# A change to a kernel

A Trainium2 kernel in raw Bass. Each change is traced through the code before it is run; then its result is given, and at the end why.

## The inputs

The reference program's inputs, by name, type and shape:

~~~text
x: float32 [8, 100, 512]
ctx_2048: float32 [8, 361, 512]
g_xattn: float32 [1]
g_ffn: float32 [1]
L0_xattn_Wq: float32 [512, 512]
L0_xattn_bq: float32 [512]
L0_xattn_Wkv: float32 [512, 1024]
L0_xattn_bkv: float32 [1024]
L0_xattn_Wp: float32 [512, 512]
L0_xattn_bp: float32 [512]
L0_ffn_Wg: float32 [16, 512]
L0_ffn_W1: float32 [16, 352, 512]
L0_ffn_W3: float32 [16, 352, 512]
L0_ffn_W2: float32 [16, 512, 352]
L0_ffn_Ws1: float32 [704, 512]
L0_ffn_Ws3: float32 [704, 512]
L0_ffn_Ws2: float32 [512, 704]
~~~

## The kernel

This version passes the check below. Parts that the changes do not touch are left out, as marked.

~~~python
import math
from contextlib import ExitStack
import concourse.bass as bass
from concourse import mybir
def gated_xattn_moe_kernel(
    nc: bass.Bass,
    x: bass.AP,
    ctx_t: bass.AP,
    g_xattn: bass.AP,
    g_ffn: bass.AP,
    wq: bass.AP,
    bq: bass.AP,
    wkv: bass.AP,
    bkv: bass.AP,
    wp: bass.AP,
    bp: bass.AP,
    wg_t: bass.AP,
    w_up: bass.AP,
    w_down: bass.AP,
    out: bass.AP,
):
    f32, bf16, i16 = mybir.dt.float32, mybir.dt.bfloat16, mybir.dt.int16
    ALU, ACT, AX = mybir.AluOpType, mybir.ActivationFunctionType, mybir.AxisListType
    P = 128
    NTOK, D = x.shape
    DC = D // P
    NKEY = ctx_t.shape[2]
    H, HD = 16, 32
    HG = P // HD
    NG = H // HG
    T = (NTOK + P - 1) // P
    TAIL = NTOK - (T - 1) * P
    KT = (NKEY + P - 1) // P
    KPAD = KT * P
    E = wg_t.shape[2]
    EX = w_up.shape[0]
    INTER = w_up.shape[2] // (2 * DC)
    IC = w_down.shape[2] // D
    IW = [min(P, INTER - P * c) for c in range(IC)]
    EG, TOPG, TOPK = 4, 2, 4
    LN_EPS = 1e-5
    QSCALE = 1.0 / math.sqrt(HD)
    LOG255 = math.log(255.0)
    BANK = 512
    BANK_SPANS = lambda banks: [(a * BANK, min(b * BANK, NKEY) - a * BANK) for a, b in zip(banks, banks[1:])]
    MAX_SPANS, MAX_BANK = BANK_SPANS([0, 2, 3, 5, 6]), [0, 2]
    EXP_SPANS, EXP_BANK = BANK_SPANS([0, 2, 4, 6]), [3, 5]
    NM, NE, OUT_BANK = len(MAX_SPANS), len(EXP_SPANS), 7
    ctx = ExitStack()
    with ctx:
        def sb(name, shape, dt):
            return ctx.enter_context(nc.sbuf_tensor(name, shape, dt))
        def sem(name):
            return ctx.enter_context(nc.semaphore(name))
        key_parts = nc.dram_tensor("key_parts", [KPAD, H * P], bf16, kind="Internal").ap()
        arena_a = sb("arena_a", [P, DC * KPAD], f32)
        arena_b = sb("arena_b", [P, 4608], f32)
        x_sb = sb("x_sb", [P, T, D], f32)
        w_qkv = sb("w_qkv", [P, 3, DC, D], f32)
        bias_rows = sb("bias_rows", [P, 3, D], f32)
        bv_col = sb("bv_col", [P, NG], f32)
        xt = sb("xt", [P, T * D], f32)
        q_t = sb("q_t", [P, H, T * P], bf16)
        v_q = sb("v_q", [P, KT, D], bf16)
# ... lines 65 to 67 left out
        proj_r = sb("proj_r", [P, 2, D], f32)
        parts = sb("parts", [P, 2, H, HG, HD], bf16)
        ident = sb("ident", [P, P], f32)
        gates = sb("gates", [P, 2], f32)
# ... lines 72 to 89 left out
        score = sb("score", [P, T, E], f32)
        tok = sb("tok", [P, T], f32)
        grp = sb("grp", [P, T, EG], f32)
        grp_rank = sb("grp_rank", [P, T, EG], f32)
        rank = sb("rank", [P, T, E], f32)
        weight = sb("weight", [P, T, EX], f32)
        before = sb("before", [P, E, E], f32)
        before_g = sb("before_g", [P, EG, EG], f32)
        ps = ctx.enter_context(nc.psum_tensor("ps", [P, 8, BANK], f32))
        ps_flat = ps[:, :, :].rearrange("p b n -> p (b n)")
        ctx_sb = arena_a[:, :].rearrange("p (k n) -> p k n", k=DC)
        def bf_view(a, cols):
            return arena_a[:, a:a + cols // 2].bitcast(bf16)
# ... lines 103 to 105 left out
        p_bf = [bf_view(half * (4 + i), KPAD) for i in range(2)]
        p_t = [bf_view(half * (6 + i), KPAD).rearrange("p (c q) -> p c q", q=P) for i in range(2)]
        UPC, DNC = 2 * DC * INTER, IC * D
        up_sb = [arena_a[:, i * (UPC + DNC):i * (UPC + DNC) + UPC].rearrange("p (w k n) -> p w k n", w=2, k=DC)
                 for i in range(2)]
        down_sb = [arena_a[:, i * (UPC + DNC) + UPC:(i + 1) * (UPC + DNC)].rearrange("p (c n) -> p c n", c=IC)
                   for i in range(2)]
        xn = arena_b[:, 0:T * D].rearrange("p (t d) -> p t d", t=T)
        v_f = arena_b[:, 0:KPAD]
        v_i = arena_b[:, KPAD:KPAD + half].bitcast(i16)
# ... lines 116 to 120 left out
        x2_t = q_f32[:, DC * T * P:2 * DC * T * P].rearrange("p (k q) -> p k q", k=DC)
        y_sb = v_q[:, :, :].rearrange("p c d -> p (c d)").bitcast(f32)[:, 0:T * D].rearrange("p (t d) -> p t d", t=T)
        wp_sb = w_qkv[:, 0, :, :]
        h_act = proj_f
        h_mul = proj_d
        h_t = proj_r
        rank_tmp = arena_b[:, 0:T * E * E].rearrange("p (t e f) -> p t e f", t=T, e=E)
        rank_eq = arena_b[:, T * E * E:2 * T * E * E].rearrange("p (t e f) -> p t e f", t=T, e=E)
        s_x, s_wq, s_wk, s_wv, s_wp, s_small = map(sem, ["x_in", "wq_in", "wk_in", "wv_in", "wp_in", "small_in"])
        s_ctx = sem("ctx_in")
        s_pad = sem("pads_zeroed")
# ... lines 132 to 135 left out
        s_tr = sem("transposes_done")
# ... lines 137 to 142 left out
        s_mid = sem("middle_part_ready")
        s_parts = sem("low_part_ready")
# ... lines 145 to 161 left out
        s_av = sem("head_output_done")
# ... lines 163 to 169 left out
        s_lg = sem("logits_done")
        s_lgc = sem("logits_centred")
        s_sc = sem("score_exps_done")
        s_w = sem("routing_weights_ready")
        s_up_in = [sem("up_weights_in_0"), sem("up_weights_in_1")]
        s_dn_in = [sem("down_weights_in_0"), sem("down_weights_in_1")]
        s_h = sem("up_products_done")
        s_silu = sem("silu_done")
        s_hm = sem("hidden_ready")
        s_htr = sem("hidden_transposes_done")
        s_ht = sem("hidden_transposed_copied")
        s_y = sem("down_product_done")
        s_ya = sem("expert_added")
        s_store = sem("output_ready")
        s_done = sem("output_stored")
        s_dve = sem("dve_chain")
        s_act = sem("act_chain")
        s_pool = sem("pool_chain")
        s_sp = sem("sp_waits_passed")
        NP = T + KT
        def spread(a, shape):
            return a.unsqueeze(2).to_broadcast(shape)
        NTILE = H * T
        UN = 2 * T
        BODIES = NTILE // UN
        EB = EX // 2
        block = ctx.enter_context(nc.Block())
        @block.sync
        def _(sp):
            sp.wait_ge(s_pad, 1)
            sp.dma_start(x_sb[:, 0:T - 1, :], x[0:(T - 1) * P, :].rearrange("(t p) d -> p t d", p=P)).then_inc(s_x, 16)
            sp.dma_start(x_sb[0:TAIL, T - 1, :], x[(T - 1) * P:NTOK, :]).then_inc(s_x, 16)
            sp.dma_start(w_qkv[:, 0, :, :], wq.rearrange("(k p) n -> p k n", p=P)).then_inc(s_wq, 16)
            sp.dma_start(bias_rows[:, 0, :], bq.unsqueeze(0).to_broadcast([P, D])).then_inc(s_small, 16)
            sp.dma_start(bias_rows[:, 1, :], bkv[0:D].unsqueeze(0).to_broadcast([P, D])).then_inc(s_small, 16)
            sp.dma_start(bias_rows[:, 2, :], bp.unsqueeze(0).to_broadcast([P, D])).then_inc(s_small, 16)
            sp.dma_start(gates[:, 0:1], g_xattn.unsqueeze(0).to_broadcast([P, 1])).then_inc(s_small, 16)
# ... lines 207 to 229 left out
            def wait_tile(sem_, value):
                sp.wait_ge(sem_, value)
                sp.sem_inc(s_sp, 1)
# ... lines 233 to 235 left out
            def transpose_p(n, k):
                wait_tile(s_conv, n - 1)
                if not isinstance(n, int) or n >= 4:
                    wait_tile(s_av, n - 3)
                sp.dma_start_transpose(p_t[k % 2], p_bf[k % 2]).then_inc(s_pt[k % 2], 16)
            def tiles(i, first, last):
                for k in range(UN):
                    n = i * UN + k
                    if not first or k >= 2:
                        transpose_p(n, k)
                    if k == 2:
                        if not first:
                            wait_tile(s_qb, NE * (i * UN))
                        load_keys(i * 2 + 1, 1)
                    if k == T + 2 and not last:
                        wait_tile(s_qb, NE * (i * UN + T))
                        load_keys(i * 2 + 2, 0)
# ... lines 253 to 258 left out
            tiles(BODIES - 1, False, True)
            for k in range(2):
                transpose_p(NTILE + k, k)
            def load_expert(e, slot):
                sp.dma_start(arena_a[:, slot * (UPC + DNC):slot * (UPC + DNC) + UPC].unsqueeze(1),
                             w_up[bass.ds(e, 1)].rearrange("e p n -> p e n")).then_inc(s_up_in[slot], 16)
                sp.dma_start(arena_a[:, slot * (UPC + DNC) + UPC:(slot + 1) * (UPC + DNC)].unsqueeze(1),
                             w_down[bass.ds(e, 1)].rearrange("e p n -> p e n")).then_inc(s_dn_in[slot], 16)
            sp.wait_ge(s_av, NTILE)
            load_expert(0, 0)
            load_expert(1, 1)
            with sp.Fori(1, EB) as b:
                for slot in range(2):
                    sp.wait_ge(s_y, (b * 2 + slot - 1) * T)
                    load_expert(b * 2 + slot, slot)
            for t in range(T):
                rows = P if t < T - 1 else TAIL
                sp.wait_ge(s_store, t + 1)
                sp.dma_start(out[t * P:t * P + rows, :], y_sb[0:rows, t, :]).then_inc(s_done, 16)
            sp.wait_ge(s_done, 16 * T)
        @block.tensor
        def _(pe):
            mm = nc.tensor.matmul
            def transpose_tokens(src, done, ready, wait_count, copied, base):
                for t in range(T):
                    pe.wait_ge(ready, wait_count(t))
# ... lines 285 to 307 left out
            NV = (NKEY + BANK - 1) // BANK
# ... lines 309 to 347 left out
            def before_tile(i, k, d):
                return (i, k - d) if k >= d else (i - 1, k - d + UN)
# ... lines 350 to 387 left out
            transpose_tokens(xn, s_tr, s_xn, lambda t: T + t + 1, s_xt, T)
            pe.wait_ge(s_xt, 2 * T)
            for t in range(T):
                for k in range(DC):
                    last = mm(ps[:, 4, t * E:(t + 1) * E], x2_t[:, k, t * P:(t + 1) * P], wg_sb[:, k, :],
                              start=(k == 0), stop=(k == DC - 1))
            last.then_inc(s_lg, 1)
            def up(b, slot, t, u):
                for w in range(2):
                    for k in range(DC):
                        last = mm(ps[:, 2 * (t % 2) + w, 0:INTER], x2_t[:, k, t * P:(t + 1) * P],
                                  up_sb[slot][:, w, k, :], start=(k == 0), stop=(k == DC - 1))
                last.then_inc(s_h, 1)
            def down(b, slot, t, u):
                pe.wait_ge(s_hm, u + 1)
                for c in range(IC):
                    last = nc.tensor.transpose(ps[0:IW[c], 4, c * P:(c + 1) * P],
                                               h_mul[:, u_par(t, slot), c * P:c * P + IW[c]], ident[:, :])
                last.then_inc(s_htr, 1)
                pe.wait_ge(s_ht, u + 1)
                for c in range(IC):
                    last = mm(ps[:, 6 + u_par(t, slot), :], h_t[0:IW[c], u_par(t, slot), c * P:(c + 1) * P],
                              down_sb[slot][0:IW[c], c, :], start=(c == 0), stop=(c == IC - 1))
                last.then_inc(s_y, 1)
            def u_par(t, slot):
                return (slot * T + t) % 2
            def experts(b, first):
                for slot in range(2):
                    pe.wait_ge(s_up_in[slot], 16 * (b + 1))
                    pe.wait_ge(s_dn_in[slot], 16 * (b + 1))
                    for t in range(T):
                        u = (b * 2 + slot) * T + t
                        if not (first and slot == 0 and t == 0):
                            pe.wait_ge(s_hm, u)
                        up(b, slot, t, u)
                        down(b, slot, t, u)
            pe.wait_ge(s_lgc, 1)
            experts(0, True)
            with pe.Fori(1, EB) as b:
                experts(b, False)
        @block.scalar
        def _(act):
            chain = [0]
            def link(ins):
                chain[0] += 1
                ins.then_inc(s_act, 1)
                act.wait_ge(s_act, chain[0])
            act.wait_ge(s_var, 1)
            nc.scalar.activation(std[:, :], std[:, :], ACT.Sqrt).then_inc(s_std, 1)
            def copy_transposed(done, count, copied, dst, scale=None):
                for t in range(T):
                    act.wait_ge(done, count + t + 1)
                    src = ps[:, t % 2, :].rearrange("p (k q) -> p k q", k=DC)
                    if scale is None:
                        last = nc.scalar.copy(dst[:, :, t * P:(t + 1) * P], src)
                    else:
                        for k in range(DC):
                            last = nc.scalar.activation(dst[:, k, t * P:(t + 1) * P], src[:, k, :], ACT.Copy,
                                                        scale=scale[:, k:k + 1])
                    last.then_inc(copied, 1)
# ... lines 448 to 461 left out
            NV = (NKEY + BANK - 1) // BANK
# ... lines 463 to 489 left out
            def tiles(i, first):
                for k in range(UN):
                    n = i * UN + k
                    exps(i, n, k)
                    if k >= 3:
                        keep_output(i, n - 3, k - 3)
                    elif not first:
                        keep_output(i - 1, n - 3, k - 3 + UN)
# ... lines 498 to 503 left out
            copy_transposed(s_otr, 0, s_ot, attn_t, v_step)
            act.wait_ge(s_var, 2)
            nc.scalar.activation(std[:, :], std[:, :], ACT.Sqrt).then_inc(s_std, 1)
            copy_transposed(s_tr, T, s_xt, x2_t)
            act.wait_ge(s_lgc, 1)
            nc.scalar.activation(score[:, :, :], logit[:, :, :], ACT.Exp).then_inc(s_sc, 1)
            def hidden(u, k):
                act.wait_ge(s_h, u + 1)
                nc.scalar.activation(h_act[:, k % 2, 0:INTER], ps[:, 2 * (k % T % 2), 0:INTER], ACT.Silu
                                     ).then_inc(s_silu, 1)
                act.wait_ge(s_htr, u + 1)
                for c in range(IC):
                    last = nc.scalar.copy(h_t[0:IW[c], k % 2, c * P:(c + 1) * P], ps[0:IW[c], 4, c * P:(c + 1) * P])
                last.then_inc(s_ht, 1)
            with act.Fori(0, EB) as b:
                for k in range(2 * T):
                    hidden(b * 2 * T + k, k)
        @block.vector
        def _(dve):
            v = nc.vector
            chain = [0]
            def link(ins):
                chain[0] += 1
                ins.then_inc(s_dve, 1)
                dve.wait_ge(s_dve, chain[0])
# ... lines 529 to 576 left out
            NV = (NKEY + BANK - 1) // BANK
# ... lines 578 to 611 left out
            def tiles(i, first, base):
                for k in range(UN):
                    n = i * UN + k
                    if k >= 2:
                        to_bf16(i, n, k - 2)
                    elif not first:
                        to_bf16(i - 1, n, k - 2 + UN)
                    maximum(i, n, k, base)
# ... lines 620 to 651 left out
            link(v.tensor_reduce(grp[:, :, :], score[:, :, :].rearrange("p t (g e) -> p t g e", g=EG), AX.X, ALU.max))
            def ranks(dst, a, n, mask, tmp, eq):
                shape = [P, T, n, n]
                other, own = a.unsqueeze(2).to_broadcast(shape), a.unsqueeze(3).to_broadcast(shape)
                v.tensor_tensor(tmp, other, own, ALU.is_gt)
                link(v.tensor_tensor(eq, other, own, ALU.is_equal))
                link(v.tensor_tensor(eq, eq, mask.unsqueeze(1).to_broadcast(shape), ALU.mult))
                link(v.tensor_tensor(tmp, tmp, eq, ALU.add))
                link(v.tensor_reduce(dst, tmp, AX.X, ALU.add))
            dve.wait_ge(s_tr, 2 * T)
            small = lambda a: arena_b[:, a:a + T * EG * EG].rearrange("p (t e f) -> p t e f", t=T, e=EG)
            dve.wait_ge(s_pool, 4)
            ranks(grp_rank[:, :, :], grp[:, :, :], EG, before_g[:, :, :], small(0), small(T * EG * EG))
            link(v.tensor_scalar(grp[:, :, :], grp_rank[:, :, :], TOPG - 0.5, None, ALU.is_lt))
            link(v.tensor_scalar(grp_rank[:, :, :], grp[:, :, :], -1.0, None, ALU.add))
            by_group = lambda a: a.rearrange("p t (g e) -> p t g e", g=EG)
# ... lines 668 to 670 left out
            link(v.tensor_tensor(by_group(logit[:, :, :]), by_group(logit[:, :, :]),
                                 grp_rank[:, :, :].unsqueeze(3).to_broadcast(gs), ALU.add))
            ranks(rank[:, :, :], logit[:, :, :], E, before[:, :, :], rank_tmp, rank_eq)
            link(v.tensor_scalar(rank[:, :, :], rank[:, :, :], TOPK - 0.5, None, ALU.is_lt))
            v.memset(weight[:, :, E:EX], 1.0)
            link(v.tensor_tensor(weight[:, :, 0:E], rank[:, :, :], score[:, :, :], ALU.mult))
            v.memset(y_sb[:, :, :], 0.0).then_inc(s_ya, 1)
            def expert_tile(b, k):
                slot, t = divmod(k, T)
                u = b * 2 * T + k
                dve.wait_ge(s_silu, u + 1)
                v.tensor_tensor(h_mul[:, k % 2, 0:INTER], ps[:, 2 * (t % 2) + 1, 0:INTER], h_act[:, k % 2, 0:INTER],
                                ALU.mult).then_inc(s_hm, 1)
                dve.wait_ge(s_y, u + 1)
                dve.wait_ge(s_ya, u + 1)
                v.scalar_tensor_tensor(y_sb[:, t, :], ps[:, 6 + k % 2, :], weight[:, t, bass.ds(b * 2 + slot, 1)],
                                       y_sb[:, t, :], ALU.mult, ALU.add).then_inc(s_ya, 1)
            with dve.Fori(0, EB) as b:
                for k in range(2 * T):
                    expert_tile(b, k)
            dve.wait_ge(s_ya, EX * T + 1)
            for t in range(T):
                v.scalar_tensor_tensor(y_sb[:, t, :], y_sb[:, t, :], gates[:, 1:2], x_sb[:, t, :],
                                       ALU.mult, ALU.add).then_inc(s_store, 1)
        @block.gpsimd
        def _(pool):
            p = nc.gpsimd
            p.memset(x_sb[:, T - 1, :], 0.0).then_inc(s_pad, 1)
            p.memset(ctx_sb[:, :, NKEY:KPAD], 0.0).then_inc(s_pool, 1)
            p.memset(ident[:, :], 0.0).then_inc(s_pool, 1)
            pool.wait_ge(s_pool, 2)
            p.affine_select(out=ident[:, :], in_=ident[:, :], compare_op=ALU.not_equal, fill=1.0, base=0,
                            pattern=[[-1, P]], channel_multiplier=1).then_inc(s_ident, 1)
            p.memset(before[:, :, :], 1.0).then_inc(s_pool, 1)
            pool.wait_ge(s_pool, 3)
            p.affine_select(out=before[:, :, :], in_=before[:, :, :], compare_op=ALU.is_gt, fill=0.0, base=0,
                            pattern=[[1, E], [-1, E]], channel_multiplier=0).then_inc(s_pool, 1)
            p.memset(before_g[:, :, :], 1.0).then_inc(s_ident, 1)
            pool.wait_ge(s_ident, 2)
            p.affine_select(out=before_g[:, :, :], in_=before_g[:, :, :], compare_op=ALU.is_gt, fill=0.0, base=0,
                            pattern=[[1, EG], [-1, EG]], channel_multiplier=0).then_inc(s_pool, 1)
            for kt in range(KT):
                j = T + kt
                b = j % 2
                heads = lambda a: a.rearrange("p (h d) -> p h d", h=H)
                pool.wait_ge(s_kd, kt + 1)
                pool.wait_ge(s_hi, kt + 1)
                p.tensor_tensor(heads(proj_r[:, b, :]), heads(proj_d[:, b, :]), parts[:, b, :, 0, :],
                                ALU.subtract).then_inc(s_rest, 1)
                pool.wait_ge(s_rest, kt + 1)
                pool.wait_ge(s_mid, kt + 1)
                p.tensor_tensor(parts[:, b, :, 2, :], heads(proj_r[:, b, :]), parts[:, b, :, 1, :],
                                ALU.subtract).then_inc(s_parts, 1)
def kernel(**inputs):
    import numpy as _np
    import concourse.bacc as _bacc
    from concourse import mybir as _mybir
    from concourse.bass_utils import run_bass_kernel_spmd as _run
    P = 128
    a = {k: _np.asarray(v) for k, v in inputs.items()}
    x, ctx = a["x"], a["ctx_2048"]
    D = x.shape[-1]
    DC = D // P
    w1, w3, w2 = a["L0_ffn_W1"], a["L0_ffn_W3"], a["L0_ffn_W2"]
    E, I = w1.shape[:2]
    s1 = a["L0_ffn_Ws1"].reshape(-1, I, D)
    s3 = a["L0_ffn_Ws3"].reshape(-1, I, D)
    s2 = a["L0_ffn_Ws2"].reshape(D, -1, I).transpose(1, 0, 2)
    IC = (I + P - 1) // P
    def up(w):
        return w.reshape(-1, I, DC, P).transpose(0, 3, 2, 1)
    def down(w):
        full = _np.zeros((w.shape[0], IC * P, D), w.dtype)
        full[:, :I] = w.transpose(0, 2, 1)
        return full.reshape(-1, IC, P, D).transpose(0, 2, 1, 3)
    ups = _np.stack([_np.concatenate([up(w1), up(s1)]), _np.concatenate([up(w3), up(s3)])], axis=2)
    downs = _np.concatenate([down(w2), down(s2)])
    laid = {
        "x": x.reshape(-1, D),
        "ctx_t": ctx.reshape(-1, DC, P).transpose(2, 1, 0),
        "g_xattn": a["g_xattn"],
        "g_ffn": a["g_ffn"],
        "wq": a["L0_xattn_Wq"],
        "bq": a["L0_xattn_bq"],
        "wkv": a["L0_xattn_Wkv"],
        "bkv": a["L0_xattn_bkv"],
        "wp": a["L0_xattn_Wp"],
        "bp": a["L0_xattn_bp"],
        "wg_t": a["L0_ffn_Wg"].reshape(E, DC, P).transpose(2, 1, 0),
        "w_up": ups.reshape(ups.shape[0], P, -1),
        "w_down": downs.reshape(downs.shape[0], P, -1),
    }
    laid = {k: _np.ascontiguousarray(v) for k, v in laid.items()}
    nc = _bacc.Bacc("TRN2", target_bir_lowering=False, num_devices=1)
    args = [nc.dram_tensor(f"in_{k}", v.shape, _mybir.dt.from_np(v.dtype), kind="ExternalInput").ap()
            for k, v in laid.items()]
    args.append(nc.dram_tensor("out_0", laid["x"].shape, _mybir.dt.float32, kind="ExternalOutput").ap())
    gated_xattn_moe_kernel(nc, *args)
    r = _run(nc, [{f"in_{k}": v for k, v in laid.items()}], core_ids=[0])
    return r.results[0]["out_0"].reshape(x.shape)
~~~

## The check

Each version is built for the chip and then run in the instruction-level simulator with its race detector on. The run must end, and the outputs must be finite and agree with the reference within bounds. A version can fail by a data race, a semaphore race, a deadlock, NaN or inf, wrong values, a read of memory that it has not written, or a refusal by the build. The simulator fills memory that was never written with NaN and refuses most reads of bytes that still belong to an earlier tile.

## Change 1, to the kernel above

~~~diff
--- before.py
+++ after.py
@@ -38,6 +38,8 @@
     IC = w_down.shape[2] // D
     IW = [min(P, INTER - P * c) for c in range(IC)]
     EG, TOPG, TOPK = 4, 2, 4
+    SHARED = EX - E
+    MAXT = (NTOK * TOPK - E) // P + E + 1
     LN_EPS = 1e-5
     QSCALE = 1.0 / math.sqrt(HD)
     LOG255 = math.log(255.0)
@@ -53,6 +55,8 @@
         def sem(name):
             return ctx.enter_context(nc.semaphore(name))
         key_parts = nc.dram_tensor("key_parts", [KPAD, H * P], bf16, kind="Internal").ap()
+        expert_in = nc.dram_tensor("expert_in", [(MAXT + 1) * P, D], f32, kind="Internal").ap()
+        expert_out = nc.dram_tensor("expert_out", [(MAXT + 1) * P, D], f32, kind="Internal").ap()
         arena_a = sb("arena_a", [P, DC * KPAD], f32)
         arena_b = sb("arena_b", [P, 4608], f32)
         x_sb = sb("x_sb", [P, T, D], f32)
@@ -92,7 +96,29 @@
         grp = sb("grp", [P, T, EG], f32)
         grp_rank = sb("grp_rank", [P, T, EG], f32)
         rank = sb("rank", [P, T, E], f32)
-        weight = sb("weight", [P, T, EX], f32)
+        sel = sb("sel", [P, T, E], f32)
+        sel_before = sb("sel_before", [P, T, E], f32)
+        sel_total = sb("sel_total", [P, E], f32)
+        slot_of = sb("slot_of", [P, T, E], f32)
+        slot_j = sb("slot_j", [P, TOPK, T], f32)
+        slot_i = sb("slot_i", [P, TOPK, T], mybir.dt.int32)
+        weight_j = sb("weight_j", [P, TOPK, T], f32)
+        valid = sb("valid", [P, 1], f32)
+        count = sb("count", [P, E], f32)
+        thresholds = sb("thresholds", [P, T - 1], f32)
+        tiles_of = sb("tiles_of", [P, E], f32)
+        first_tile = sb("first_tile", [P, E], f32)
+        end_tile = sb("end_tile", [P, E], f32)
+        tile_no = sb("tile_no", [P, MAXT], f32)
+        tile_expert = sb("tile_expert", [P, MAXT], f32)
+        tile_tmp = sb("tile_tmp", [P, MAXT], f32)
+        n_pairs = sb("n_pairs", [P, 1], mybir.dt.int32)
+        weight_col = sb("weight_col", [P, MAXT], mybir.dt.int32)
+        weight_need = sb("weight_need", [P, MAXT], mybir.dt.int32)
+        end_step = sb("end_step", [P, E], mybir.dt.int32)
+        iota_i = sb("iota_i", [P, MAXT], mybir.dt.int32)
+        upper = sb("upper", [P, P], f32)
+        ones = sb("ones", [P, P], f32)
         before = sb("before", [P, E, E], f32)
         before_g = sb("before_g", [P, EG, EG], f32)
         ps = ctx.enter_context(nc.psum_tensor("ps", [P, 8, BANK], f32))
@@ -106,10 +132,10 @@
         p_bf = [bf_view(half * (4 + i), KPAD) for i in range(2)]
         p_t = [bf_view(half * (6 + i), KPAD).rearrange("p (c q) -> p c q", q=P) for i in range(2)]
         UPC, DNC = 2 * DC * INTER, IC * D
-        up_sb = [arena_a[:, i * (UPC + DNC):i * (UPC + DNC) + UPC].rearrange("p (w k n) -> p w k n", w=2, k=DC)
-                 for i in range(2)]
-        down_sb = [arena_a[:, i * (UPC + DNC) + UPC:(i + 1) * (UPC + DNC)].rearrange("p (c n) -> p c n", c=IC)
-                   for i in range(2)]
+        SLOT = UPC + DNC
+        x_rows = xt[:, 0:2 * D].rearrange("p (b d) -> p b d", b=2)
+        xe_t = xt[:, 2 * D:4 * D].rearrange("p (b k q) -> p b k q", b=2, k=DC)
+        y_rows = xt[:, 4 * D:6 * D].rearrange("p (b d) -> p b d", b=2)
         xn = arena_b[:, 0:T * D].rearrange("p (t d) -> p t d", t=T)
         v_f = arena_b[:, 0:KPAD]
         v_i = arena_b[:, KPAD:KPAD + half].bitcast(i16)
@@ -124,8 +150,16 @@
         h_act = proj_f
         h_mul = proj_d
         h_t = proj_r
-        rank_tmp = arena_b[:, 0:T * E * E].rearrange("p (t e f) -> p t e f", t=T, e=E)
-        rank_eq = arena_b[:, T * E * E:2 * T * E * E].rearrange("p (t e f) -> p t e f", t=T, e=E)
+        v_q32 = v_q[:, :, :].rearrange("p c d -> p (c d)").bitcast(f32)
+        rank_tmp = arena_a[:, 2 * SLOT:2 * SLOT + T * E * E].rearrange("p (t e f) -> p t e f", t=T, e=E)
+        rank_eq = v_q32[:, T * D:T * D + T * E * E].rearrange("p (t e f) -> p t e f", t=T, e=E)
+        part_words = parts[:, :, :, :, :].rearrange("p b h g d -> p (b h g d)").bitcast(f32)
+        past = part_words[:, 0:MAXT * E].rearrange("p (s e) -> p s e", e=E)
+        prefix = part_words[:, MAXT * E:(MAXT + E) * E].rearrange("p (e f) -> p e f", f=E)
+        over = part_words[:, (MAXT + E) * E:(MAXT + E + T - 1) * E].rearrange("p (e t) -> p e t", e=E)
+        pick = part_words[:, (MAXT + E + T - 1) * E:(MAXT + E + 2 * T - 1) * E].rearrange("p (t e) -> p t e", e=E)
+        NGATHER = 8
+        gathered = arena_b[:, 0:NGATHER * D].rearrange("p (b d) -> p b d", b=NGATHER)
         s_x, s_wq, s_wk, s_wv, s_wp, s_small = map(sem, ["x_in", "wq_in", "wk_in", "wv_in", "wp_in", "small_in"])
         s_ctx = sem("ctx_in")
         s_pad = sem("pads_zeroed")
@@ -170,29 +204,42 @@
         s_lg = sem("logits_done")
         s_lgc = sem("logits_centred")
         s_sc = sem("score_exps_done")
-        s_w = sem("routing_weights_ready")
-        s_up_in = [sem("up_weights_in_0"), sem("up_weights_in_1")]
-        s_dn_in = [sem("down_weights_in_0"), sem("down_weights_in_1")]
+        s_sel = sem("selection_ready")
+        s_pos = sem("positions_done")
+        s_slots = sem("slots_ready")
+        s_zero = sem("zeros_ready")
+        s_xz = sem("expert_in_zeroed")
+        s_scat = [sem(f"tokens_scattered_{j}") for j in range(TOPK)]
+        s_win = [sem("weights_in_0"), sem("weights_in_1")]
+        s_wready = sem("expert_weights_ready")
+        s_xr = [sem("expert_rows_in_0"), sem("expert_rows_in_1")]
+        s_xtr = sem("expert_rows_transposes_done")
+        s_xec = sem("expert_rows_transposed_copied")
         s_h = sem("up_products_done")
         s_silu = sem("silu_done")
         s_hm = sem("hidden_ready")
         s_htr = sem("hidden_transposes_done")
         s_ht = sem("hidden_transposed_copied")
         s_y = sem("down_product_done")
-        s_ya = sem("expert_added")
+        s_ya = sem("down_product_read")
+        s_ys = [sem("expert_rows_out_0"), sem("expert_rows_out_1")]
+        s_gat = [sem(f"outputs_gathered_{b}") for b in range(NGATHER)]
+        s_comb = sem("output_combined")
         s_store = sem("output_ready")
         s_done = sem("output_stored")
         s_dve = sem("dve_chain")
         s_act = sem("act_chain")
         s_pool = sem("pool_chain")
         s_sp = sem("sp_waits_passed")
+        def rows_in(s, q):
+            return 16 * (s // 2 + 1) if isinstance(s, int) else (s - q) * 8 + 16
         NP = T + KT
         def spread(a, shape):
             return a.unsqueeze(2).to_broadcast(shape)
         NTILE = H * T
         UN = 2 * T
         BODIES = NTILE // UN
-        EB = EX // 2
+        SU = SHARED * T
         block = ctx.enter_context(nc.Block())
         @block.sync
         def _(sp):
@@ -259,18 +306,27 @@
             tiles(BODIES - 1, False, True)
             for k in range(2):
                 transpose_p(NTILE + k, k)
-            def load_expert(e, slot):
-                sp.dma_start(arena_a[:, slot * (UPC + DNC):slot * (UPC + DNC) + UPC].unsqueeze(1),
-                             w_up[bass.ds(e, 1)].rearrange("e p n -> p e n")).then_inc(s_up_in[slot], 16)
-                sp.dma_start(arena_a[:, slot * (UPC + DNC) + UPC:(slot + 1) * (UPC + DNC)].unsqueeze(1),
-                             w_down[bass.ds(e, 1)].rearrange("e p n -> p e n")).then_inc(s_dn_in[slot], 16)
+            def load_weights(n):
+                slot = n % 2
+                sp.dma_start(arena_a[:, slot * SLOT:slot * SLOT + UPC], w_up[n]).then_inc(s_win[slot], 16)
+                sp.dma_start(arena_a[:, slot * SLOT + UPC:(slot + 1) * SLOT], w_down[n]).then_inc(s_win[slot], 16)
             sp.wait_ge(s_av, NTILE)
-            load_expert(0, 0)
-            load_expert(1, 1)
-            with sp.Fori(1, EB) as b:
-                for slot in range(2):
-                    sp.wait_ge(s_y, (b * 2 + slot - 1) * T)
-                    load_expert(b * 2 + slot, slot)
+            load_weights(0)
+            load_weights(1)
+            for n in range(2, EX):
+                sp.wait_ge(s_win[n % 2], 32 * (n // 2))
+                sp.sem_inc(s_wready, 1)
+                if n - 2 < SHARED:
+                    sp.wait_ge(s_y, T * (n - 1))
+                else:
+                    if n - 2 == SHARED:
+                        sp.wait_ge(s_slots, 1)
+                    e = n - 2 - SHARED
+                    sp.wait_ge(s_y, sp.value_load(end_step[0:1, e:e + 1], min_val=1, max_val=SU + MAXT))
+                load_weights(n)
+            for n in range(EX, EX + 2):
+                sp.wait_ge(s_win[n % 2], 32 * (n // 2))
+                sp.sem_inc(s_wready, 1)
             for t in range(T):
                 rows = P if t < T - 1 else TAIL
                 sp.wait_ge(s_store, t + 1)
@@ -392,39 +448,84 @@
                     last = mm(ps[:, 4, t * E:(t + 1) * E], x2_t[:, k, t * P:(t + 1) * P], wg_sb[:, k, :],
                               start=(k == 0), stop=(k == DC - 1))
             last.then_inc(s_lg, 1)
-            def up(b, slot, t, u):
-                for w in range(2):
-                    for k in range(DC):
-                        last = mm(ps[:, 2 * (t % 2) + w, 0:INTER], x2_t[:, k, t * P:(t + 1) * P],
-                                  up_sb[slot][:, w, k, :], start=(k == 0), stop=(k == DC - 1))
-                last.then_inc(s_h, 1)
-            def down(b, slot, t, u):
+            pe.wait_ge(s_sel, 1)
+            flat = lambda a: a.rearrange("p t e -> p (t e)")
+            mm(ps[:, 5, 0:T * E], upper[:, :], flat(sel[:, :, :]), start=True, stop=False)
+            mm(ps[:, 5, 0:T * E], ones[:, :], flat(sel_before[:, :, :]), start=False, stop=True)
+            mm(ps[:, 6, 0:E], ones[:, :], sel_total[:, :], start=True, stop=True).then_inc(s_pos, 1)
+            def up(src, col, q, w):
+                for k in range(DC):
+                    last = mm(ps[:, 1 + 2 * q + w, 0:INTER], src(k),
+                              arena_a[:, bass.ds(col + (w * DC + k) * INTER, INTER)],
+                              start=(k == 0), stop=(k == DC - 1))
+                return last
+            def transpose_hidden(u, q):
                 pe.wait_ge(s_hm, u + 1)
+                if not isinstance(u, int) or u >= 1:
+                    pe.wait_ge(s_ht, u)
                 for c in range(IC):
-                    last = nc.tensor.transpose(ps[0:IW[c], 4, c * P:(c + 1) * P],
-                                               h_mul[:, u_par(t, slot), c * P:c * P + IW[c]], ident[:, :])
+                    last = nc.tensor.transpose(ps[0:IW[c], 5, c * P:(c + 1) * P],
+                                               h_mul[:, q, c * P:c * P + IW[c]], ident[:, :])
                 last.then_inc(s_htr, 1)
+            def down(u, col, q):
                 pe.wait_ge(s_ht, u + 1)
+                if not isinstance(u, int) or u >= 2:
+                    pe.wait_ge(s_ya, u - 1)
                 for c in range(IC):
-                    last = mm(ps[:, 6 + u_par(t, slot), :], h_t[0:IW[c], u_par(t, slot), c * P:(c + 1) * P],
-                              down_sb[slot][0:IW[c], c, :], start=(c == 0), stop=(c == IC - 1))
+                    last = mm(ps[:, 6 + q, :], h_t[0:IW[c], q, c * P:(c + 1) * P],
+                              arena_a[0:IW[c], bass.ds(col + UPC + c * D, D)], start=(c == 0), stop=(c == IC - 1))
                 last.then_inc(s_y, 1)
-            def u_par(t, slot):
-                return (slot * T + t) % 2
-            def experts(b, first):
-                for slot in range(2):
-                    pe.wait_ge(s_up_in[slot], 16 * (b + 1))
-                    pe.wait_ge(s_dn_in[slot], 16 * (b + 1))
-                    for t in range(T):
-                        u = (b * 2 + slot) * T + t
-                        if not (first and slot == 0 and t == 0):
-                            pe.wait_ge(s_hm, u)
-                        up(b, slot, t, u)
-                        down(b, slot, t, u)
-            pe.wait_ge(s_lgc, 1)
-            experts(0, True)
-            with pe.Fori(1, EB) as b:
-                experts(b, False)
+            def transpose_rows(s, q):
+                pe.wait_ge(s_xr[q], rows_in(s, q))
+                if not isinstance(s, int) or s >= 1:
+                    pe.wait_ge(s_xec, s)
+                for k in range(DC):
+                    last = nc.tensor.transpose(ps[:, 0, k * P:(k + 1) * P], x_rows[:, q, k * P:(k + 1) * P],
+                                               ident[:, :])
+                last.then_inc(s_xtr, 1)
+            for u in range(SU):
+                part, t = divmod(u, T)
+                q = u % 2
+                if t == 0:
+                    pe.wait_ge(s_wready, part + 1)
+                src = lambda k: x2_t[:, k, t * P:(t + 1) * P]
+                if u >= 2:
+                    pe.wait_ge(s_hm, u - 1)
+                up(src, (part % 2) * SLOT, q, 0)
+                if u:
+                    transpose_hidden(u - 1, 1 - q)
+                up(src, (part % 2) * SLOT, q, 1).then_inc(s_h, 1)
+                if u:
+                    down(u - 1, ((u - 1) // T % 2) * SLOT, 1 - q)
+            transpose_rows(0, 0)
+            def routed(s, q, col, col_before):
+                u = SU + s
+                src = lambda k: xe_t[:, q, k, :]
+                pe.wait_ge(s_xec, s + 1)
+                pe.wait_ge(s_hm, u - 1)
+                up(src, col, q, 0)
+                transpose_hidden(u - 1, 1 - q)
+                up(src, col, q, 1).then_inc(s_h, 1)
+                transpose_rows(s + 1, 1 - q)
+                down(u - 1, col_before, 1 - q)
+            def column(s):
+                pe.wait_ge(s_wready, pe.value_load(weight_need[0:1, bass.ds(s, 1)], min_val=1, max_val=EX))
+                return column_at(s)
+            def column_at(s):
+                return pe.value_load(weight_col[0:1, bass.ds(s, 1)], min_val=0, max_val=SLOT)
+            def pair(b):
+                c0 = column(b * 2)
+                c1_before = ((SU - 1) // T % 2) * SLOT if isinstance(b, int) and b == 0 else column_at(b * 2 - 1)
+                routed(b * 2, 0, c0, c1_before)
+                c1 = column(b * 2 + 1)
+                routed(b * 2 + 1, 1, c1, c0)
+            pe.wait_ge(s_slots, 1)
+            pairs = pe.value_load(n_pairs[0:1, 0:1], min_val=E // 2, max_val=MAXT // 2)
+            pair(0)
+            with pe.Fori(1, pairs) as b:
+                pair(b)
+            transpose_hidden(SU + pairs * 2 - 1, 1)
+            down(SU + pairs * 2 - 1, column_at(pairs * 2 - 1), 1)
         @block.scalar
         def _(act):
             chain = [0]
@@ -507,17 +608,32 @@
             copy_transposed(s_tr, T, s_xt, x2_t)
             act.wait_ge(s_lgc, 1)
             nc.scalar.activation(score[:, :, :], logit[:, :, :], ACT.Exp).then_inc(s_sc, 1)
-            def hidden(u, k):
+            def silu(u, q):
                 act.wait_ge(s_h, u + 1)
-                nc.scalar.activation(h_act[:, k % 2, 0:INTER], ps[:, 2 * (k % T % 2), 0:INTER], ACT.Silu
-                                     ).then_inc(s_silu, 1)
+                nc.scalar.activation(h_act[:, q, 0:INTER], ps[:, 1 + 2 * q, 0:INTER], ACT.Silu).then_inc(s_silu, 1)
+            def copy_hidden(u, q):
                 act.wait_ge(s_htr, u + 1)
                 for c in range(IC):
-                    last = nc.scalar.copy(h_t[0:IW[c], k % 2, c * P:(c + 1) * P], ps[0:IW[c], 4, c * P:(c + 1) * P])
+                    last = nc.scalar.copy(h_t[0:IW[c], q, c * P:(c + 1) * P], ps[0:IW[c], 5, c * P:(c + 1) * P])
                 last.then_inc(s_ht, 1)
-            with act.Fori(0, EB) as b:
-                for k in range(2 * T):
-                    hidden(b * 2 * T + k, k)
+            def copy_rows(s, q):
+                act.wait_ge(s_xtr, s + 1)
+                nc.scalar.copy(xe_t[:, q, :, :], ps[:, 0, :].rearrange("p (k q) -> p k q", k=DC)).then_inc(s_xec, 1)
+            for u in range(SU):
+                if u:
+                    copy_hidden(u - 1, (u - 1) % 2)
+                silu(u, u % 2)
+            copy_rows(0, 0)
+            def routed(s, q):
+                copy_hidden(SU + s - 1, 1 - q)
+                silu(SU + s, q)
+                copy_rows(s + 1, 1 - q)
+            act.wait_ge(s_slots, 1)
+            pairs = act.value_load(n_pairs[0:1, 0:1], min_val=E // 2, max_val=MAXT // 2)
+            with act.Fori(0, pairs) as b:
+                for q in range(2):
+                    routed(b * 2 + q, q)
+            copy_hidden(SU + pairs * 2 - 1, 1)
         @block.vector
         def _(dve):
             v = nc.vector
@@ -658,10 +774,11 @@
                 link(v.tensor_tensor(eq, eq, mask.unsqueeze(1).to_broadcast(shape), ALU.mult))
                 link(v.tensor_tensor(tmp, tmp, eq, ALU.add))
                 link(v.tensor_reduce(dst, tmp, AX.X, ALU.add))
-            dve.wait_ge(s_tr, 2 * T)
-            small = lambda a: arena_b[:, a:a + T * EG * EG].rearrange("p (t e f) -> p t e f", t=T, e=EG)
-            dve.wait_ge(s_pool, 4)
-            ranks(grp_rank[:, :, :], grp[:, :, :], EG, before_g[:, :, :], small(0), small(T * EG * EG))
+            small = lambda a: a.rearrange("p t e f -> p (t e f)")[:, 0:T * EG * EG].rearrange(
+                "p (t e f) -> p t e f", t=T, e=EG)
+            dve.wait_ge(s_pool, 8)
+            dve.wait_ge(s_av, NTILE)
+            ranks(grp_rank[:, :, :], grp[:, :, :], EG, before_g[:, :, :], small(rank_tmp), small(rank_eq))
             link(v.tensor_scalar(grp[:, :, :], grp_rank[:, :, :], TOPG - 0.5, None, ALU.is_lt))
             link(v.tensor_scalar(grp_rank[:, :, :], grp[:, :, :], -1.0, None, ALU.add))
             by_group = lambda a: a.rearrange("p t (g e) -> p t g e", g=EG)
@@ -671,27 +788,95 @@
             link(v.tensor_tensor(by_group(logit[:, :, :]), by_group(logit[:, :, :]),
                                  grp_rank[:, :, :].unsqueeze(3).to_broadcast(gs), ALU.add))
             ranks(rank[:, :, :], logit[:, :, :], E, before[:, :, :], rank_tmp, rank_eq)
-            link(v.tensor_scalar(rank[:, :, :], rank[:, :, :], TOPK - 0.5, None, ALU.is_lt))
-            v.memset(weight[:, :, E:EX], 1.0)
-            link(v.tensor_tensor(weight[:, :, 0:E], rank[:, :, :], score[:, :, :], ALU.mult))
-            v.memset(y_sb[:, :, :], 0.0).then_inc(s_ya, 1)
-            def expert_tile(b, k):
-                slot, t = divmod(k, T)
-                u = b * 2 * T + k
+            link(v.tensor_scalar(sel[:, :, :], rank[:, :, :], TOPK - 0.5, None, ALU.is_lt))
+            link(v.tensor_scalar(sel[:, T - 1, :], sel[:, T - 1, :], valid[:, 0:1], None, ALU.mult))
+            link(v.memset(sel_before[:, 0, :], 0.0))
+            for t in range(1, T):
+                link(v.tensor_tensor(sel_before[:, t, :], sel_before[:, t - 1, :], sel[:, t - 1, :], ALU.add))
+            v.tensor_tensor(sel_total[:, :], sel_before[:, T - 1, :], sel[:, T - 1, :], ALU.add).then_inc(s_sel, 1)
+            for j in range(TOPK):
+                link(v.scalar_tensor_tensor(pick[:, :, :], rank[:, :, :], float(j), score[:, :, :],
+                                            ALU.is_equal, ALU.mult))
+                link(v.tensor_reduce(weight_j[:, j, :], pick[:, :, :], AX.X, ALU.add))
+            dve.wait_ge(s_pos, 1)
+            link(v.tensor_copy(count[:, :], ps[:, 6, 0:E]))
+            shape = [P, E, T - 1]
+            link(v.tensor_tensor(over[:, :, :], count[:, :].unsqueeze(2).to_broadcast(shape),
+                                 thresholds[:, :].unsqueeze(1).to_broadcast(shape), ALU.is_gt))
+            link(v.tensor_reduce(tiles_of[:, :], over[:, :, :], AX.X, ALU.add))
+            link(v.tensor_scalar(tiles_of[:, :], tiles_of[:, :], 1.0, None, ALU.add))
+            link(v.tensor_tensor(prefix[:, :, :], before[:, :, :],
+                                 tiles_of[:, :].unsqueeze(1).to_broadcast([P, E, E]), ALU.mult))
+            link(v.tensor_reduce(first_tile[:, :], prefix[:, :, :], AX.X, ALU.add))
+            link(v.tensor_tensor(end_tile[:, :], first_tile[:, :], tiles_of[:, :], ALU.add))
+            link(v.tensor_scalar(end_step[:, :], end_tile[:, :], float(SU), None, ALU.add))
+            link(v.tensor_scalar(n_pairs[:, :], end_tile[:, E - 1:E], 0.5, 0.25, ALU.mult, ALU.add))
+            link(v.tensor_scalar(first_tile[:, :], first_tile[:, :], float(P), None, ALU.mult))
+            link(v.tensor_tensor(slot_of[:, :, :], ps[:, 5, 0:T * E].rearrange("p (t e) -> p t e", t=T),
+                                 first_tile[:, :].unsqueeze(1).to_broadcast([P, T, E]), ALU.add))
+            for j in range(TOPK):
+                link(v.scalar_tensor_tensor(pick[:, :, :], rank[:, :, :], float(j), slot_of[:, :, :],
+                                            ALU.is_equal, ALU.mult))
+                link(v.tensor_reduce(slot_j[:, j, :], pick[:, :, :], AX.X, ALU.add))
+            link(v.tensor_copy(slot_i[:, :, :], slot_j[:, :, :]))
+            shape = [P, MAXT, E]
+            link(v.tensor_tensor(past[:, :, :], end_tile[:, :].unsqueeze(1).to_broadcast(shape),
+                                 tile_no[:, :].unsqueeze(2).to_broadcast(shape), ALU.is_le))
+            link(v.tensor_reduce(tile_expert[:, :], past[:, :, :], AX.X, ALU.add))
+            link(v.tensor_scalar(tile_expert[:, :], tile_expert[:, :], float(E - 1), None, ALU.min))
+            link(v.tensor_scalar(weight_need[:, :], tile_expert[:, :], float(SHARED + 1), None, ALU.add))
+            link(v.tensor_scalar(weight_col[:, :], tile_expert[:, :], 0.5, -0.25, ALU.mult, ALU.add))
+            link(v.tensor_scalar(tile_tmp[:, :], weight_col[:, :], -2.0, None, ALU.mult))
+            link(v.tensor_tensor(tile_tmp[:, :], tile_tmp[:, :], tile_expert[:, :], ALU.add))
+            v.tensor_scalar(weight_col[:, :], tile_tmp[:, :], float(SLOT), None, ALU.mult).then_inc(s_slots, 1)
+            def gate(u, q):
                 dve.wait_ge(s_silu, u + 1)
-                v.tensor_tensor(h_mul[:, k % 2, 0:INTER], ps[:, 2 * (t % 2) + 1, 0:INTER], h_act[:, k % 2, 0:INTER],
+                if not isinstance(u, int) or u >= 2:
+                    dve.wait_ge(s_htr, u - 1)
+                v.tensor_tensor(h_mul[:, q, 0:INTER], ps[:, 2 + 2 * q, 0:INTER], h_act[:, q, 0:INTER],
                                 ALU.mult).then_inc(s_hm, 1)
+            def keep_shared(u):
+                part, t = divmod(u, T)
                 dve.wait_ge(s_y, u + 1)
-                dve.wait_ge(s_ya, u + 1)
-                v.scalar_tensor_tensor(y_sb[:, t, :], ps[:, 6 + k % 2, :], weight[:, t, bass.ds(b * 2 + slot, 1)],
-                                       y_sb[:, t, :], ALU.mult, ALU.add).then_inc(s_ya, 1)
-            with dve.Fori(0, EB) as b:
-                for k in range(2 * T):
-                    expert_tile(b, k)
-            dve.wait_ge(s_ya, EX * T + 1)
-            for t in range(T):
-                v.scalar_tensor_tensor(y_sb[:, t, :], y_sb[:, t, :], gates[:, 1:2], x_sb[:, t, :],
-                                       ALU.mult, ALU.add).then_inc(s_store, 1)
+                if part == 0:
+                    v.tensor_copy(y_sb[:, t, :], ps[:, 6 + u % 2, :]).then_inc(s_ya, 1)
+                else:
+                    dve.wait_ge(s_ya, u)
+                    v.tensor_tensor(y_sb[:, t, :], ps[:, 6 + u % 2, :], y_sb[:, t, :], ALU.add).then_inc(s_ya, 1)
+            def keep_routed(s, q):
+                dve.wait_ge(s_y, SU + s + 1)
+                if not isinstance(s, int) or s >= 2:
+                    dve.wait_ge(s_ys[q], rows_in(s, q) - 16)
+                v.tensor_copy(y_rows[:, q, :], ps[:, 6 + (SU + q) % 2, :]).then_inc(s_ya, 1)
+            for u in range(SU):
+                gate(u, u % 2)
+                if u:
+                    keep_shared(u - 1)
+            gate(SU, 0)
+            keep_shared(SU - 1)
+            gate(SU + 1, 1)
+            keep_routed(0, 0)
+            pairs = dve.value_load(n_pairs[0:1, 0:1], min_val=E // 2, max_val=MAXT // 2)
+            with dve.Fori(1, pairs) as b:
+                gate(SU + b * 2, 0)
+                keep_routed(b * 2 - 1, 1)
+                gate(SU + b * 2 + 1, 1)
+                keep_routed(b * 2, 0)
+            keep_routed(pairs * 2 - 1, 1)
+            for n in range(T * TOPK):
+                t, j = divmod(n, TOPK)
+                rows = P if t < T - 1 else TAIL
+                dve.wait_ge(s_gat[n % NGATHER], 16 * (n // NGATHER + 1))
+                if n == 0:
+                    dve.wait_ge(s_ya, SU)
+                if j:
+                    dve.wait_ge(s_comb, n)
+                v.scalar_tensor_tensor(y_sb[0:rows, t, :], gathered[0:rows, n % NGATHER, :], weight_j[0:rows, j, t:t + 1],
+                                       y_sb[0:rows, t, :], ALU.mult, ALU.add).then_inc(s_comb, 1)
+                if j == TOPK - 1:
+                    dve.wait_ge(s_comb, n + 1)
+                    v.scalar_tensor_tensor(y_sb[0:rows, t, :], y_sb[0:rows, t, :], gates[0:rows, 1:2],
+                                           x_sb[0:rows, t, :], ALU.mult, ALU.add).then_inc(s_store, 1)
         @block.gpsimd
         def _(pool):
             p = nc.gpsimd
@@ -709,6 +894,17 @@
             pool.wait_ge(s_ident, 2)
             p.affine_select(out=before_g[:, :, :], in_=before_g[:, :, :], compare_op=ALU.is_gt, fill=0.0, base=0,
                             pattern=[[1, EG], [-1, EG]], channel_multiplier=0).then_inc(s_pool, 1)
+            p.memset(ones[:, :], 1.0).then_inc(s_pool, 1)
+            pool.wait_ge(s_pool, 6)
+            p.affine_select(out=upper[:, :], in_=ones[:, :], compare_op=ALU.is_gt, fill=0.0, base=0,
+                            pattern=[[1, P]], channel_multiplier=-1).then_inc(s_pool, 1)
+            p.affine_select(out=valid[:, :], in_=ones[:, 0:1], compare_op=ALU.is_gt, fill=0.0, base=TAIL,
+                            pattern=[[0, 1]], channel_multiplier=-1).then_inc(s_zero, 1)
+            p.iota(iota_i[:, :], [[1, MAXT]], base=0, channel_multiplier=0).then_inc(s_zero, 1)
+            pool.wait_ge(s_zero, 2)
+            p.tensor_copy(tile_no[:, :], iota_i[:, :]).then_inc(s_zero, 1)
+            pool.wait_ge(s_zero, 3)
+            p.tensor_scalar(thresholds[:, :], tile_no[:, 1:T], float(P), None, ALU.mult).then_inc(s_pool, 1)
             for kt in range(KT):
                 j = T + kt
                 b = j % 2
@@ -721,6 +917,45 @@
                 pool.wait_ge(s_mid, kt + 1)
                 p.tensor_tensor(parts[:, b, :, 2, :], heads(proj_r[:, b, :]), parts[:, b, :, 1, :],
                                 ALU.subtract).then_inc(s_parts, 1)
+            pool.wait_ge(s_mid, KT)
+            pool.wait_ge(s_parts, KT)
+            p.memset(proj_r[:, 0, :], 0.0).then_inc(s_zero, 1)
+            pool.wait_ge(s_zero, 4)
+            pool.dma_start(expert_in.rearrange("(n p) d -> p n d", p=P),
+                           proj_r[:, 0, :].unsqueeze(1).to_broadcast([P, MAXT + 1, D])).then_inc(s_xz, 16)
+            pool.wait_ge(s_slots, 1)
+            pool.wait_ge(s_xz, 16)
+            for n in range(T * TOPK):
+                t, j = divmod(n, TOPK)
+                rows = P if t < T - 1 else TAIL
+                p.indirect_dma_start(out=expert_in, out_offset=bass.IndirectOffsetOnAxis(ap=slot_i[0:rows, j, t:t + 1], axis=0),
+                                     in_=xn[0:rows, t, :], in_offset=None).then_inc(s_scat[j], 16)
+            for j in range(TOPK):
+                pool.wait_ge(s_scat[j], 16 * T)
+            def load_rows(s, q):
+                pool.dma_start(x_rows[:, q, :], expert_in[bass.ds(s * P, P), :]).then_inc(s_xr[q], 16)
+            def store_rows(s, q):
+                pool.wait_ge(s_ya, SU + s + 1)
+                pool.dma_start(expert_out[bass.ds(s * P, P), :], y_rows[:, q, :]).then_inc(s_ys[q], 16)
+            load_rows(0, 0)
+            load_rows(1, 1)
+            pairs = pool.value_load(n_pairs[0:1, 0:1], min_val=E // 2, max_val=MAXT // 2)
+            with pool.Fori(0, pairs) as b:
+                for q in range(2):
+                    s = b * 2 + q
+                    pool.wait_ge(s_xtr, s + 1)
+                    load_rows(s + 2, q)
+                    store_rows(s, q)
+            for q in range(2):
+                pool.wait_ge(s_ys[q], pairs * 16)
+            for n in range(T * TOPK):
+                t, j = divmod(n, TOPK)
+                rows = P if t < T - 1 else TAIL
+                if n >= NGATHER:
+                    pool.wait_ge(s_comb, n - NGATHER + 1)
+                p.indirect_dma_start(out=gathered[0:rows, n % NGATHER, :], out_offset=None, in_=expert_out,
+                                     in_offset=bass.IndirectOffsetOnAxis(ap=slot_i[0:rows, j, t:t + 1], axis=0)
+                                     ).then_inc(s_gat[n % NGATHER], 16)
 def kernel(**inputs):
     import numpy as _np
     import concourse.bacc as _bacc
@@ -743,8 +978,8 @@
         full = _np.zeros((w.shape[0], IC * P, D), w.dtype)
         full[:, :I] = w.transpose(0, 2, 1)
         return full.reshape(-1, IC, P, D).transpose(0, 2, 1, 3)
-    ups = _np.stack([_np.concatenate([up(w1), up(s1)]), _np.concatenate([up(w3), up(s3)])], axis=2)
-    downs = _np.concatenate([down(w2), down(s2)])
+    ups = _np.stack([_np.concatenate([up(s1), up(w1)]), _np.concatenate([up(s3), up(w3)])], axis=2)
+    downs = _np.concatenate([down(s2), down(w2)])
     laid = {
         "x": x.reshape(-1, D),
         "ctx_t": ctx.reshape(-1, DC, P).transpose(2, 1, 0),
~~~

### Trace

1. Hunks in order.
- Constants: `SHARED`, `MAXT`.
- DRAM: `expert_in` and `expert_out`, (MAXT+1)*P rows each.
- SBUF: routing tensors `sel`, `slot_i`, `count`, `end_step`, `upper`, `ones` and others; `weight` goes.
- Views: `x_rows`, `xe_t`, `y_rows` over `xt`; `rank_tmp` over `arena_a` past 2*SLOT; `rank_eq` over `v_q`; `past`, `prefix`, `over`, `pick` over `parts`; `gathered` over `arena_b`. `h_t = proj_r` stays.
- Semaphores: `s_sel`, `s_pos`, `s_slots`, `s_zero`, `s_xz`, `s_scat`, `s_win`, `s_wready`, `s_xr`, `s_xtr`, `s_xec`, `s_ys`, `s_gat`, `s_comb`.
- SP: weights load statically, shared experts first.
- PE: position matmuls in banks 5 and 6; up products in banks 1..4, hidden transposes in bank 5, row transposes in bank 0, down in banks 6 and 7.
- ACT, DVE: shared loop, then a dynamic pair loop; DVE also routes and combines.
- Pool: masks, zeroing of `expert_in` from `proj_r`, scatters, row loads and stores, gathers.
- Host: shared weights put first.

2. Do the position banks clash with the hidden work? PE writes banks 5 and 6 and increments `s_pos`; DVE reads `count` and later `slot_of`. The next bank 5 write is `transpose_hidden(0, 0)`, after `pe.wait_ge(s_hm, u + 1)` = 1. That increment is `gate(0, 0)`, behind the linked `slot_of` read on DVE. Bank 6 is next written by `down(0, ..)`, later still. Bank 4 held logits, and PE passes `s_sel` first. Closed by the wait on `s_hm`.

3. Up banks: u=0 uses 1,2; u=1 uses 3,4; u=2 returns to 1,2 after `pe.wait_ge(s_hm, u - 1)` = 1. `gate(0)` has then read bank 2, and it waited for `s_silu` 1, so bank 1 was read. For a routed s=0, u=SU, the wait is SU-1, which covers u=SU-2. Sound.

4. `h_mul[q]` rewritten by `gate(2)`: `dve.wait_ge(s_htr, u - 1)` = 1 orders it after transpose 0. `h_t[q]` rewritten by `copy_hidden(2)` needs `s_htr` 3; PE issues `down(0)` before transpose 2, and the Trainium skill's TensorE page says matmuls complete in program order. The steady-state reuse closes.

5. Weight slots: n=2 waits `s_win[0]` for 32, adds to `s_wready`, then waits `s_y` for T, the end of shared part 0. For routed experts the wait is `end_step`=SU+end_tile, loaded after `s_slots`. The two DMAs of a slot share a semaphore, but only the full 32 per slot is awaited and no later pair starts before it. No early count is possible.

6. Routed rows: `load_rows(s + 2, q)` follows `s_xtr` s+1, so the previous row load was consumed. `keep_routed(2, 0)` waits `rows_in(2,0)-16`: for symbolic s=2, 2*8+16-16 = 16, so store 0 has completed. `xe_t[1-q]` is rewritten by ACT after transposes that PE issues behind the reading up. The views are ordered within the loop.

7. Is `expert_in` ordered? `pool.wait_ge(s_xz, 16)` precedes the scatters, and all `s_scat[j]` reach 16*T before loading. Slots picked are distinct by rank, expert and prefix, so no duplicate index. Padded slots hold zeros. All gathered slots have been stored, because Pool waits `s_ys[q]` for pairs*16. DRAM contents close.

8. Do pairs cover the last tile? `end*0.5+0.25`: end 5 gives 2.75, end 6 gives 3.25, so nearest conversion gives 3 and 3. `weight_col` by 0.5e-0.25 gives 0.25→0 for e=1 and 0.75→1 for e=2. These rely on rounding to nearest, and the Trainium skill does not say the mode. The last prefetch index is 2*pairs+1; the bound MAXT is not evaluated here. This stays a modest risk.

9. The new aliases. `rank_tmp` and `rank_eq` are written after `dve.wait_ge(s_av, NTILE)`, so PE has finished with `p_t` and `v_q`. `gathered` overwrites `xn` after the scatters, which Pool awaited. `y_sb` follows `rank_eq` on DVE in a disjoint range. These three close on their waits.

10. The remaining alias is `proj_r`. Pool now runs `p.memset(proj_r[:, 0, :], 0.0).then_inc(s_zero, 1)` after `s_mid` and `s_parts`, then `pool.dma_start(expert_in..., proj_r[:, 0, :]...).then_inc(s_xz, 16)`. The same bytes are `h_t[:, 0, :]`, written by ACT in `copy_hidden(0, 0)`: `nc.scalar.copy(h_t[0:IW[c], q, c * P:...], ps[0:IW[c], 5, ...])`. What orders that copy after the DMA's read?

11. Follow the copy backwards. ACT waits `s_htr` 1, from PE `transpose_hidden(0, 0)`; PE waited `s_hm` 1 from `gate(0, 0)`; DVE waited `s_silu` 1 and, earlier, `s_pos`, `s_av` NTILE and `s_pool` 8. `s_pool` 8 counts: ctx pad, ident, before, its select, before_g select, ones, upper, thresholds. All eight come before Pool's kt loop, so before the memset. `s_wready` comes from SP, which waits only weights, `s_av`, `s_y` and `s_slots` here.

12. Who awaits `s_xz` and `s_zero`? Both names are new and all their uses are printed: `s_zero` at 2, 3, 4 and `s_xz` at 16, each by Pool. Pool's next signal to PE is `s_xr`, awaited in `transpose_rows(0, 0)` after the whole shared loop. For u=1, `transpose_hidden(0, 0)` precedes it. So no edge leads from the zero DMA, or the memset, to ACT's write at u=0; rewrites at u=2 and later shared tiles of even u have none either.

13. Could the attention chain supply it? The memset sits after `pool.wait_ge(s_parts, KT)`, and attention depends on `s_parts`, incremented before the memset. A long attention makes the DMA finish first in time, but that is timing rather than a wait. In the other direction, Pool waits on `s_slots` after issuing the DMA, which orders nothing for ACT.

14. The gather tail: DVE waits `s_gat[n % 8]`, Pool reuses a buffer after `s_comb` n-7, and `s_comb` chains the adds into `y_sb`. It closes.

15. Weighing: the rounding and prefetch bound are open but unproven. The unordered pair, the DMA reading `proj_r[:, 0, :]` against ACT writing `h_t` buffer 0, is present on every schedule as a missing edge, and is met in the first shared tile. A detector that orders accesses by semaphores would be expected to report it as a data race; only one judging by elapsed time would let it through.

Verdict before the run: it fails with a data race (chance of passing: 27 in 100).

### Result

The version failed with a data race.

~~~text
RaceCondition: Single-core race (core 0)
WRITE(proj_r) without proper synchronization with prior op READ(proj_r) that updates expert_in_zeroed to 16, but this WRITE only waited on expert_in_zeroed >= 0. The prior op is SDMA packets on SWDGE queue 0 (qPoolDynamic) engines 0,1,2,3,4,5,6,7,8,9,10,11,12,13,14,15 (#0 on engine 0).
Prior Instruction I-11470 :  PL DMACopy wait:S[zeros_ready]>=4 out=[dt.float32@expert_in_set:[[512, 128], [65536, 42], [1, 512]]] in=[dt.float32@proj_r_set:[[1024, 128], [0, 42], [1, 512]]] queue=qPoolDynamic mode=Copy oob_is_err=True cce_op=AluOpType.bypass single_packet=False ant_dge_precooked=False  update:S[expert_in_zeroed]+=16
Current Instruction I-8544 : ACT TensorCopy wait:S[hidden_transposes_done]>=1 out=[dt.float32@proj_r_set:[[1024, 128], [1, 128]]] in=[dt.float32@ps_set+2560:[[4096, 128], [1, 128]]] 
~~~

## Trying a fix

Steps 10 to 12 found this: I-8544 is `copy_hidden(0, 0)`, I-11470 the zero DMA whose `expert_in_zeroed` 16 ACT never awaits. ACT must wait. Separately, SP awaits `s_y` T before `s_wready` 2, while PE wants 2 before `down(T - 1)`: announce each load on arrival.

~~~diff
--- before.py
+++ after.py
@@ -314,7 +314,10 @@
             load_weights(0)
             load_weights(1)
+            def announce(n):
+                sp.wait_ge(s_win[n % 2], 32 * (n // 2 + 1))
+                sp.sem_inc(s_wready, 1)
+            announce(0)
+            announce(1)
             for n in range(2, EX):
-                sp.wait_ge(s_win[n % 2], 32 * (n // 2))
-                sp.sem_inc(s_wready, 1)
                 if n - 2 < SHARED:
                     sp.wait_ge(s_y, T * (n - 1))
@@ -325,7 +328,5 @@
                     sp.wait_ge(s_y, sp.value_load(end_step[0:1, e:e + 1], min_val=1, max_val=SU + MAXT))
                 load_weights(n)
-            for n in range(EX, EX + 2):
-                sp.wait_ge(s_win[n % 2], 32 * (n // 2))
-                sp.sem_inc(s_wready, 1)
+                announce(n)
             for t in range(T):
                 rows = P if t < T - 1 else TAIL
@@ -609,4 +610,5 @@
             act.wait_ge(s_lgc, 1)
             nc.scalar.activation(score[:, :, :], logit[:, :, :], ACT.Exp).then_inc(s_sc, 1)
+            act.wait_ge(s_xz, 16)
             def silu(u, q):
                 act.wait_ge(s_h, u + 1)
~~~

ACT's wait for the full 16 orders every `h_t` write after the DMA and its memset; Pool reaches that DMA without needing the expert loop. SP now announces weights n before waiting for the last `down` of n-1, so neither side waits on the other; `s_wready` still ends at EX. Open are the rounding in `n_pairs` and `weight_col`, and whether scatters into distinct rows of `expert_in` are taken as overlapping. A pass is more likely than not. Chance of passing: 66 in 100.

The patched version ran through, but was refused by a rule of the check.

~~~text
negative_wait: it waits on a semaphore against a negative constant, or a register that may be negative, for which a chip waits for ever: leave such a wait out: ['DVE_tmp_11209']
~~~

### A second try, on top of the first

The race is gone and the run now ends, so the first cause held; a second refusal shows that the race had hidden. `DVE_tmp_11209` is a DVE register, and the message names no line. The vector block's only wait counts whose constant can carry them below zero are the two uses of `rows_in(s, q) - 16` with q = 1. For s = `b * 2 - 1` it is 16*b - 16, zero at b = 1; for s = `pairs * 2 - 1` it is 16*pairs - 16. Which of the two was named is not told. A repair must form both counts without a subtraction. Loading the number of pairs less one does so: the loop starts at 0 and waits for 16*b and 16*b + 16, the tail for 16*`last`.

~~~diff
--- before.py
+++ after.py
@@ -114,4 +114,5 @@
         tile_tmp = sb("tile_tmp", [P, MAXT], f32)
         n_pairs = sb("n_pairs", [P, 1], mybir.dt.int32)
+        n_last = sb("n_last", [P, 1], mybir.dt.int32)
         weight_col = sb("weight_col", [P, MAXT], mybir.dt.int32)
         weight_need = sb("weight_need", [P, MAXT], mybir.dt.int32)
@@ -814,4 +815,5 @@
             link(v.tensor_scalar(end_step[:, :], end_tile[:, :], float(SU), None, ALU.add))
             link(v.tensor_scalar(n_pairs[:, :], end_tile[:, E - 1:E], 0.5, 0.25, ALU.mult, ALU.add))
+            link(v.tensor_scalar(n_last[:, :], end_tile[:, E - 1:E], 0.5, -0.75, ALU.mult, ALU.add))
             link(v.tensor_scalar(first_tile[:, :], first_tile[:, :], float(P), None, ALU.mult))
             link(v.tensor_tensor(slot_of[:, :, :], ps[:, 5, 0:T * E].rearrange("p (t e) -> p t e", t=T),
@@ -846,8 +848,8 @@
                     dve.wait_ge(s_ya, u)
                     v.tensor_tensor(y_sb[:, t, :], ps[:, 6 + u % 2, :], y_sb[:, t, :], ALU.add).then_inc(s_ya, 1)
-            def keep_routed(s, q):
+            def keep_routed(s, q, stored=None):
                 dve.wait_ge(s_y, SU + s + 1)
-                if not isinstance(s, int) or s >= 2:
-                    dve.wait_ge(s_ys[q], rows_in(s, q) - 16)
+                if stored is not None:
+                    dve.wait_ge(s_ys[q], stored)
                 v.tensor_copy(y_rows[:, q, :], ps[:, 6 + (SU + q) % 2, :]).then_inc(s_ya, 1)
             for u in range(SU):
@@ -859,11 +861,11 @@
             gate(SU + 1, 1)
             keep_routed(0, 0)
-            pairs = dve.value_load(n_pairs[0:1, 0:1], min_val=E // 2, max_val=MAXT // 2)
-            with dve.Fori(1, pairs) as b:
-                gate(SU + b * 2, 0)
-                keep_routed(b * 2 - 1, 1)
-                gate(SU + b * 2 + 1, 1)
-                keep_routed(b * 2, 0)
-            keep_routed(pairs * 2 - 1, 1)
+            last = dve.value_load(n_last[0:1, 0:1], min_val=E // 2 - 1, max_val=MAXT // 2 - 1)
+            with dve.Fori(0, last) as b:
+                gate(SU + b * 2 + 2, 0)
+                keep_routed(b * 2 + 1, 1, b * 16)
+                gate(SU + b * 2 + 3, 1)
+                keep_routed(b * 2 + 2, 0, b * 16 + 16)
+            keep_routed(last * 2 + 1, 1, last * 16)
             for n in range(T * TOPK):
                 t, j = divmod(n, TOPK)
~~~

The loop runs as often as before over the same tiles, each count unchanged in value, and no wait count of a register on DVE has a negative constant left. `n_last` rounds with `n_pairs`: for an end of 5 or 6, 1.75 and 2.25 give 2 beside 3. It takes one more column of SBUF. Should the rule treat any loaded value as perhaps negative, it would still refuse; the other engines' counts were not named, so a pass is likely. Chance of passing: 80 in 100.

The patched version passed the check.

The pass confirms that the race and the refusal are gone. The first patch cures the race and, by the code, a hang that no run tested alone. The second leaves every count's value, never below zero, as it was, so it only quiets the check. "The vector block's only wait counts" and "no wait count of a register on DVE has a negative constant left" hold of printed lines. That a repair "must form both counts without a subtraction" is too strict: the message names one register, and the kernel above passes with `sp.wait_ge(s_y, (b * 2 + slot - 1) * T)` in a loop from 1. Not run on a chip.

## Why change 1 failed

The rule is the detector's: a write must be ordered after a DMA's prior read of the same bytes, and here ACT's write waits neither directly nor through a chain for the count that the DMA raises. Before the change Pool's last access to `proj_r` raised `s_parts`, on which attention, and so ACT's expert copies, likely rest through left-out lines. The new DMA comes after that signal.

The second rule is the check's: a register's wait count must not be one that may be negative, even where its value never is.

On a chip the edge is missing too, and the DMA page ties landed data to the full count. Yet by the code an overlap could put only finite hidden values into padding rows: the scatters come later, and no `slot_i` picks padding. Output harm from this pair is therefore not expected (not run).

The trace in hindsight. The forecast was right. Steps 10 to 12 hold and decided it, though step 10 calls `proj_r` the remaining alias while the new views over `parts` go unchecked.

Step 5 missed the hang over `s_wready` (not run alone). The race stands at u=0, before it. Step 6 worked the store count for s=2 and did not ask whether the check could rule out a negative count at odd s.

Step 8's prefetch doubt closes: the message shows 42 blocks, so MAXT is 41, pairs at most 20 by its declared `max_val`, and the last index 41 then fits. Rounding is settled only for the simulator, by the patched version, which keeps those lines.

To carry over. When a change makes a DMA read a buffer that has an alias, check that the alias's next writer is ordered, directly or through a chain, after that DMA's read, as by a wait on its completion semaphore. When a refill loop also announces readiness, check that the announcement does not sit behind a wait that its consumer satisfies only after that announcement. Form a loop's wait counts so that the check can rule out a negative one; a subtraction as such is not refused.
